# A change to a kernel

A Trainium2 kernel in raw Bass. Each change is traced through the code before it is run; then its result is given, and at the end why.

## The inputs

From the reference program:

~~~python
kernel_name = 'mk_vit_tower_d2_tok_img1024_r4_d8ce14'
~~~

The reference program's inputs, by name, type and shape:

~~~text
x: float32 [16, 3, 96, 96]
L0_tok_W_lin: float32 [256, 768]
L0_tok_b_lin: float32 [256]
L0_tok_class_token: float32 [1, 1, 256]
L0_tok_position_embeddings: float32 [1, 37, 256]
L0_attn_w_q: float32 [256, 1024]
L0_attn_w_k: float32 [256, 1024]
L0_attn_w_v: float32 [256, 1024]
L0_attn_w_o: float32 [1024, 256]
L0_attn_rel_bias_table: float32 [32, 16]
L0_ffn_router_w: float32 [7, 256]
L0_ffn_w_gate: float32 [7, 256, 1024]
L0_ffn_w_up: float32 [7, 256, 1024]
L0_ffn_w_down: float32 [7, 1024, 256]
L0_ffn_sw_gate: float32 [1, 256, 1024]
L0_ffn_sw_up: float32 [1, 256, 1024]
L0_ffn_sw_down: float32 [1, 1024, 256]
L1_attn_W_delta: float32 [256, 256]
L1_attn_b_delta: float32 [256]
L1_attn_W_value: float32 [256, 256]
L1_attn_b_value: float32 [256]
L1_ffn_W_r: float32 [256, 256]
L1_ffn_W_k: float32 [256, 256]
L1_ffn_W_v: float32 [256, 256]
L1_ffn_mu_r: float32 [256]
L1_ffn_mu_k: float32 [256]
~~~

## The kernel

This version passes the check below. Parts that the changes do not touch are left out, as marked.

~~~python
import math
from contextlib import ExitStack
import numpy as np
import concourse.bass as bass
from concourse import mybir
F32 = mybir.dt.float32
F32R = mybir.dt.float32r
ACT = mybir.ActivationFunctionType
ALU = mybir.AluOpType
AX = mybir.AxisListType
P = 128
B = 16
# ... lines 13 to 15 left out
T = NP + 1
N = B * T
D = 256
KD = D // P
FP = 3 * PATCH * PATCH
KF = FP // P
HEADS = 16
# ... lines 23 to 26 left out
REL = 2 * T - 1
MR = 48
# ... lines 29 to 33 left out
NC = N // C
BC = B // C
NPC = BC * NP
PAIRS = B // 2
# ... lines 38 to 71 left out
def pat(a, off, *dims):
    return bass.AP(a.tensor, a.offset + off, [list(a.ap[0])] + [list(d) for d in dims])
def vit_tower(nc, blocks, par, const, table, w_q, w_k, w_v, w_o, w_gate, w_up, w_down, w_l1, out):
    ctx = ExitStack()
    with ctx:
# ... lines 77 to 82 left out
        hT = sb("hT", KD * N)
# ... lines 84 to 97 left out
        ones = sb("ones_over_d", P)
        zero = sb("zeros", P)
        blank = sb("blank_rows", 2 * D)
        small = sb("small", 24)
# ... lines 102 to 107 left out
        brows = nc.dram_tensor("bias_rows", (HEADS, MR * REL), F32).ap()
# ... lines 109 to 158 left out
        XW = B * (T + 1)
# ... lines 160 to 170 left out
        r1 = L1W + 4 * KD * N
        assert rx + (E + 2) * R + TT * D <= r1 and E * N <= rx + E * R
        rcb = cb[:, CB_R:CB]
        comb, count = vreg[:, r1:r1 + 40], vreg[:, r1 + 40:r1 + 41]
        row_f, tok_w = vreg[:, r1 + 41:r1 + 51], vreg[:, r1 + 56:r1 + 66]
        L1AT = (HID // 2, HID + HID // 2, W1 + HID // 2, W1 + HID + HID // 2)
        def last_w(i, k, m):
            o = (L1AT[i] if i < 4 else 2 * W1 + KH // 2 * D) + k * D + m * P
            return ws[:, o:o + P]
        tmp = [vreg[:, o:o + KD * N] for o in [L1W + k * KD * N for k in range(4)] + [0, KD * N]]
        silu_k, prod_k = ptb[:, 2 * NC:4 * NC], sreg[:, 4 * G:4 * G + 2 * NC]
        silu_b, prod_b, wprod_b = (sreg[:, k * 2 * NC:(k + 1) * 2 * NC] for k in range(3))
        route = sreg[:, 4 * G + 2 * NC:3072]
        ex, sel = route[:, 0:35], route[:, 265:305]
        bias_t = ptb[0:HEADS, 0:REL]
        cbe = ptb[:, 0:N]
        ident = cb[:, CB_ID:CB_ID + P]
        XT = [(0, 4, 4, 0), (4, 8, 7, 0), (8, 10, 7, 0)]
        assert XT[-1][1] == TT * KD
        LG0, POS0, TOT0 = 0, 48, 88
        def route_bank(t):
            return 7 if t < TA else 6
        count_i = ctx.enter_context(nc.sbuf_tensor("count_i", [P, 1], mybir.dt.int32))
# ... lines 194 to 200 stand in the diff
            "d_zero d_rows d_x1 d_x2 xt_mm xt_ok sel_set pos_mm count_set rows_set acc_ok "
            "g_mm g_silu g_mul g_hi g_lo xg_mm g_xh g_xl g_y y_ok r_scaled mixed spread_mm hot_ok slot_ok yw_hi yw_lo merged "
            "b_mm b_silu b_mul b_hi b_lo b_dn "
            "rt_mm rt_shift rt_exp dve_chain comb_set cb_mm cb_ev "
            "up_lo dn0_hi dn0_lo gu_mm silu_ok gate_mul "
            "weighted cbe_set hid_hi hid_lo dn_mm moe_mm ra_mm ra_sig "
            "mix_mul mixr_mul mix_ok rk_mm r_sig k_relu k_sq vv_mm gated out_ok out0_ok").split()}
        d_patch = [sem(f"d_patch{i}") for i in range(KF)]
        d_late = [sem(f"d_late{i}") for i in range(C)]
        d_vm = [sem(f"d_vm{i}") for i in range(C)]
        d_w = [sem(f"d_w{i}") for i in range(3)]
        w_hi = [sem(f"w_hi{i}") for i in range(3)]
        w_lo = [sem(f"w_lo{i}") for i in range(3)]
        HALVES = ("g0", "u0", "g1", "u1")
        PARTS = HALVES + ("dn",)
        d_e = {n: sem(f"d_{n}") for n in PARTS}
        hi_e = {n: sem(f"hi_{n}") for n in PARTS}
        lo_e = {n: sem(f"lo_{n}") for n in PARTS}
        d_y = [sem(f"d_y{i}") for i in range(2)]
        d_back = [sem(f"d_back{t}") for t in range(TT)]
        def bank(k, cols=512, off=0):
            return ps[:, k, off:off + cols]
        def slot_rows(a, e, n=1):
# ... lines 224 to 256 left out
        def mean_bank(L, c):
            if L == 2:
                return bank(4 + 2 * c, NC)
            if (L, c) == (0, 1):
                return bank(7, NC)
            return bank(6, NC, P) if L == 1 and c == 1 else bank(2 * c, NC)
# ... lines 263 to 268 left out
        def rows_of(a, c, m):
            return a[:, m * N + c * NC:m * N + (c + 1) * NC]
        block = ctx.enter_context(nc.Block())
        @block.sync
        def _(sp):
            for k in range(KF):
                r = slice(k * FB, (k + 1) * FB)
                sp.dma_start(vreg[:, r], blocks[:, r]).then_inc(d_patch[k], 16)
            sp.dma_start(pb[:], par).then_inc(s["d_par"], 16)
            for i in range(C):
                r = slice(KF * FB + i * KF // C * NPC, KF * FB + (i + 1) * KF // C * NPC)
                sp.dma_start(vreg[:, r], blocks[:, r]).then_inc(d_late[i], 16)
            sp.dma_start(cb[:, 0:CB_ID], const[:, 0:CB_ID]).then_inc(s["d_bias_in"], 16)
            sp.dma_start(tb[0:BUCKETS, :], table).then_inc(s["d_bias_in"], 16)
            def gather_tokens(g, *pieces):
                at = 0
                for o, n in pieces:
                    sp.dma_start(pat(xv, 2 * KD * P * (g - 3) + at, [P, 2 * KD], [1, n]).bitcast(F32),
                                 pat(xs[:], o, [NT, 2 * KD], [1, n]).bitcast(F32)).then_inc(s["d_xv"], 16)
                    at += n
            def part(p):
                return ws[:, p * W1:(p + 1) * W1]
            def rows(w, k):
                return w.rearrange("(k p) n -> p k n", p=P)
            sp.dma_start(part(2).rearrange("p (k n) -> p k n", k=KD), rows(w_v, KD)).then_inc(d_w[2], 16)
            sp.dma_start(part(1).rearrange("p (k n) -> p k n", k=KD), rows(w_k, KD)).then_inc(d_w[1], 16)
            sp.dma_start(part(0).rearrange("p (k n) -> p k n", k=KD), rows(w_q, KD)).then_inc(d_w[0], 16)
# ... lines 296 to 303 stand in the diff
                             bass.AP(brows.tensor, brows.offset + T - 1, [[REL - 1, MR], [MR * REL, HEADS], [1, T]])
                             ).then_inc(s["d_bias"], 16)
            sp.wait_ge(w_lo[2], 1)
            sp.wait_ge(s["up_lo"], 1)
            sp.wait_ge(s["v_mm"], 1)
            sp.dma_start(part(2).rearrange("p (k n) -> p k n", k=HP), rows(w_o, HP)).then_inc(d_w[2], 16)
            def evicted(g):
                sp.wait_ge(s["v_ev_act"], g + 1)
                sp.wait_ge(s["v_ev_dve"], g + 1)
            def move(c, pair, to, rows):
                sp.dma_start(v_all[to:to + rows.shape[0], pair * INNER:(pair + 1) * INNER], rows).then_inc(d_vm[c], 16)
            def evicted_rows(g, r0, n):
                return v_rows_of(V_PAIR[g], r0, n) if V_PAIR[g] is not None else sq[r0:r0 + n, 0:INNER]
            def move_torn(g, i):
                r = torn(i)
                move(1, 6, r.start, evicted_rows(g, 3 * T, r.stop - r.start))
            evicted(0)
            move(0, 1, 0, evicted_rows(0, T, MR))
            evicted(1)
            move(0, 2, VR - MR, evicted_rows(1, T2 - MR, MR))
            sp.wait_ge(s["ln_lo"], 2)
            gather_tokens(3, (3 * T, 2 * T), (8 * T, T), (TORN * T + torn(2).start, T - torn(2).start))
            gather_tokens(4, (13 * T, 3 * T), (TORN * T + torn(1).start, GIVEN))
            sp.wait_ge(s["gap_set"], 4)
            evicted(2)
            move(1, 4, VR - MR, evicted_rows(2, T2 - MR, MR))
            move_torn(2, 0)
            evicted(3)
            move(0, 1, T2, evicted_rows(3, 0, MR))
            move(0, 2, 0, evicted_rows(3, T, MR))
            move(1, 4, 0, evicted_rows(3, T2, MR))
# ... lines 335 to 337 left out
            move(1, 6, VR - MR, evicted_rows(4, T2 - MR, MR))
# ... lines 339 to 359 left out
            sp.wait_ge(s["const_set"], 7)
# ... lines 361 to 410 left out
            def send(m0, m1, c):
                sp.dma_start(out.rearrange("(m p) n -> p m n", p=P)[:, m0:m1, c * NC:(c + 1) * NC],
                             chunk(tmp[5], c)[:, m0:m1, :]).then_inc(s["d_out"], 16)
# ... lines 414 to 421 left out
        def _(pool):
            g = nc.gpsimd
            g.memset(zero[:], 0.0).then_inc(s["const_set"], 1)
            g.memset(ones[:], 1.0 / D).then_inc(s["const_set"], 1)
            g.memset(eps[:], EPS).then_inc(s["const_set"], 1)
            for a in (xnf, xh, xl):
                g.memset(pat(a[:], N, [NT, KD], [1, NT - N]).bitcast(F32), 0.0).then_inc(s["const_set"], 1)
            g.memset(bias[0:QR, :], 0.0).then_inc(s["gap_set"], 1)
            g.memset(sreg[0:QR, 0:3 * SC], 0.0).then_inc(s["gap_set"], 1)
            g.memset(blank[0:SP, :], 0.0).then_inc(s["const_set"], 1)
            for pair in (PPC + 1, PPC + 2):
                g.memset(v_all[0:VR, pair * INNER:(pair + 1) * INNER], 0.0).then_inc(s["gap_set"], 1)
            def sum_tokens(L, c):
                pool.wait_ge(s["h_ready"], 4 * L + 2 * c + KD)
                g.tensor_tensor(rows_of(sq, c, 0), rows_of(hT, c, 0), rows_of(hT, c, 1), ALU.add).then_inc(s["stat_sum"], 1)
            def sum_squares(L, c):
                pool.wait_ge(s["ln_sq"], centred(L, c) + 1)
                g.tensor_tensor(rows_of(sq, c, 0), rows_of(sq, c, 0), rows_of(sq, c, 1), ALU.add).then_inc(s["stat_sum"], 1)
# ... lines 440 to 462 left out
            for t in range(2 * HP + 1):
# ... lines 464 to 468 left out
                if t >= 1:
# ... lines 470 to 472 left out
                    g.tensor_tensor(sc, sc, pat(stat[0:QR, :], (u % 3) * 24 + 16, [1, 8], [0, T]),
                                    ALU.mult).then_inc(s["normed"], 1)
# ... lines 475 to 518 left out
            with pool.Else():
                def dense_expert(e):
                    def weigh(u):
                        pool.wait_ge(s["gate_mul"], e * 16 + (u + 1 - BACK))
                        pool.wait_ge(s["hid_lo"], e * 16 + (u - 1 - BACK))
                        g.tensor_tensor(wprod_b[:, (u % 2) * NC:(u % 2 + 1) * NC],
                                        prod_b[:, (u % 2) * NC:(u % 2 + 1) * NC],
                                        cbe[:, (u // 8) * NC:(u // 8 + 1) * NC], ALU.mult).then_inc(s["weighted"], 1)
# ... lines 527 to 550 left out
                g.memset(small[:, 16:17], 0.0).then_inc(s["xg_mm"], E - 1)
# ... lines 552 to 555 left out
            for c in range(C):
                for m in range(KD):
                    pool.wait_ge(s["ln_xn"], 8 + 2 * c + m)
                    g.tensor_scalar(pat(tmp[4], m * N + c * NC, [T, BC], [1, T]),
                                    pat(xnf[:], m * XW + c * BC * (T + 1), [T + 1, BC], [1, T]),
                                    small[:, 4 + m:5 + m], None, ALU.mult).then_inc(s["mixr_mul"], 1)
            for i, (m, c) in enumerate(MC[:3]):
                r = slice(m * N + c * NC, m * N + (c + 1) * NC)
                pool.wait_ge(s["gated"], i + 1)
                g.tensor_tensor(tmp[5][:, r], hT[:, r], tmp[2][:, r], ALU.add).then_inc(s["out0_ok"], 1)
        @block.scalar
        def _(act):
# ... lines 568 to 578 left out
            for k in range(FULL, KF):
                act.wait_ge(d_patch[k], 16)
                a.activation(wh[:, k * D:(k + 1) * D], wlin_s(k), ACT.Copy).then_inc(s["tok_hi"], 1)
                a.activation(patch_h[:, patch_at(k, 0)], patch_s(k, 0), ACT.Copy).then_inc(s["tok_hi"], 1)
            for k in range(FULL, KF):
                act.wait_ge(d_late[k // (KF // C)], 16)
                a.activation(patch_h[:, patch_at(k, 1)], patch_s(k, 1), ACT.Copy).then_inc(s["tok_hi"], 1)
            def preload(func, j):
                a.activation(small[:, 8 + j:9 + j], eps[:, 0:1], func)
            def square(L, c):
                if (L, c) in FINE:
                    for m in range(KD):
                        act.wait_ge(s["ln_xc"], centred(L, c) + m + 1)
                        a.activation(rows_of(sq, c, m), rows_of(xc, c, m), ACT.Square).then_inc(s["ln_sq"], 1)
                else:
                    act.wait_ge(s["ln_xc"], centred(L, c) + 1)
                    a.activation(chunk(sq[:], c), chunk(xc[:], c), ACT.Square).then_inc(s["ln_sq"], 1)
# ... lines 596 to 607 left out
            act.wait_ge(s["const_set"], 6)
            square(0, 0)
# ... lines 610 to 614 left out
            act.wait_ge(s["tok_mm"], 4)
# ... lines 616 to 618 left out
            square(0, 1)
# ... lines 620 to 674 left out
            square(1, 0)
# ... lines 676 to 697 left out
            for u in range(FRONT):
                silu(0, u)
                if u == 0:
                    shared_high(0)
                    square(1, 1)
# ... lines 703 to 761 left out
            with act.If(act.value_load(count_i[0:1, 0:1]) <= HELD):
# ... lines 763 to 820 left out
                square(2, 0)
                back_high(3)
            with act.Else():
# ... lines 824 to 840 left out
                square(2, 0)
            def sigmoid_tables():
                a.preload_act_table_set("sigmoid_and_others")
            def delta(c, m):
# ... lines 845 to 847 left out
                a.activation(tmp[0][:, r], bank(4 + i, NC), ACT.Sigmoid,
                             bias=pb[:, PB_BD + m:PB_BD + m + 1]).then_inc(s["ra_sig"], 1)
                act.wait_ge(s["ra_sig"], 2 * i + 1)
                a.activation(tmp[2][:, r], tmp[0][:, r], ACT.Copy, scale=-1.0, bias=1.0).then_inc(s["ra_sig"], 1)
            def previous(c, m):
                act.wait_ge(s["ln_xn"], 8 + 2 * c + m)
                a.activation(pat(tmp[1], m * N + c * NC, [T, BC], [1, T]),
                             pat(xnf[:], m * XW + c * BC * (T + 1), [T + 1, BC], [1, T]),
                             ACT.Copy, scale=small[:, 6 + m:7 + m]).then_inc(s["mix_mul"], 1)
            def relu_first(c):
                act.wait_ge(s["rk_mm"], 4 * c + 2)
                a.activation(chunk(tmp[1], c), pat(bank(2 * c), 0, [512, KD], [1, NC]),
                             ACT.Relu).then_inc(s["k_relu"], 1)
            def receptance(c):
                for m in range(KD):
                    i = KD * c + m
                    act.wait_ge(s["rk_mm"], 4 * c + 3 + m)
                    a.activation(tmp[0][:, m * N + c * NC:m * N + (c + 1) * NC], bank(4 + i, NC),
                                 ACT.Sigmoid).then_inc(s["r_sig"], 1)
            log_exp_tables()
            root(2, 0)
            sigmoid_tables()
            delta(0, 0)
            square(2, 1)
            log_exp_tables()
            root(2, 1)
            sigmoid_tables()
# ... lines 875 to 882 stand in the diff
            previous(0, 1)
            root(3, 1)
            previous(1, 0)
            previous(1, 1)
            relu_first(0)
            sigmoid_tables()
            receptance(0)
            relu_first(1)
            receptance(1)
        @block.vector
        def _(dve):
            v = nc.vector
            chain = [0]
            def link(ins):
                chain[0] += 1
                ins.then_inc(s["dve_chain"], 1)
                dve.wait_ge(s["dve_chain"], chain[0])
            def sub(o, x, hi):
                return v.tensor_tensor(o, x, hi.bitcast(F32), ALU.subtract)
            def columns_low(p, h, ready):
                dve.wait_ge(w_hi[p], ready)
                sub(columns(wl, p, h), columns(ws, p, h), columns(wh, p, h)).then_inc(w_lo[p], 1)
            def patch_low(k, c, split):
                dve.wait_ge(s["tok_hi"], split)
                sub(patch_l[:, patch_at(k, c)], patch_s(k, c), patch_h[:, patch_at(k, c)]).then_inc(s["tok_lo"], 1)
            SPLIT0 = 2 * (KF - FULL)
            for k in range(FULL, KF):
                r = slice(k * D, (k + 1) * D)
                dve.wait_ge(s["tok_hi"], 2 * (k - FULL) + 1)
                sub(wl[:, r], wlin_s(k), wh[:, r]).then_inc(s["tok_lo"], 1)
                patch_low(k, 0, 2 * (k - FULL) + 2)
            dve.wait_ge(s["d_par"], 16)
# ... lines 915 to 921 stand in the diff
                v.scalar_tensor_tensor(out=pat(hT[:], m * N + c * NC + 1, [T, BC], [1, NP]),
                                       in0=bank(4 + i, NPC).rearrange("p (b n) -> p b n", b=BC),
                                       scalar=pb[:, PB_BLIN + m:PB_BLIN + m + 1],
                                       in1=pat(pb[:], PB_POS + m * T + 1, [0, BC], [1, NP]),
                                       op0=ALU.add, op1=ALU.add).then_inc(s["h_ready"], 1)
            def centre(L, c):
                dve.wait_ge(s["ln_mean"], 2 * L + c + 1)
                if (L, c) in FINE:
                    for m in range(KD):
                        v.tensor_tensor(rows_of(xc, c, m), rows_of(hT, c, m), mean_bank(L, c),
                                        ALU.subtract).then_inc(s["ln_xc"], 1)
                else:
                    v.tensor_tensor(chunk(xc[:], c), chunk(hT[:], c), pat(mean_bank(L, c), 0, [0, KD], [1, NC]),
                                    ALU.subtract).then_inc(s["ln_xc"], 1)
            def normal(L, c):
                dve.wait_ge(s["ln_rs"], 2 * L + c + 1)
                if (L, c) in FINE:
                    for m in range(KD):
                        v.tensor_tensor(xnf[:, m * NT + c * NC:m * NT + (c + 1) * NC], rows_of(xc, c, m),
                                        rstd[:, c * NC:(c + 1) * NC], ALU.mult).then_inc(s["ln_xn"], 1)
                else:
                    v.tensor_tensor(chunk(xnf[:], c, NT), chunk(xc[:], c), pat(rstd[:], c * NC, [0, KD], [1, NC]),
                                    ALU.mult).then_inc(s["ln_xn"], 1)
# ... lines 945 to 948 left out
                dve.wait_ge(s["v_mm"], 2 * g + 2)
                v.tensor_copy(v_half(g, 1), ps[0:V_ROWS[g], v_bank(g, 1), :]).then_inc(s["v_ev_dve"], 1)
            embedded(0)
            embedded(1)
            patch_low(FULL, 1, SPLIT0 + 1)
            patch_low(FULL + 1, 1, SPLIT0 + 2)
            centre(0, 0)
            patch_low(FULL + 2, 1, SPLIT0 + 3)
            patch_low(FULL + 3, 1, SPLIT0 + 4)
            columns_low(2, 1, 1)
            dve.wait_ge(s["bias_mm"], 1)
            v.tensor_copy(bias_t, bank(5, REL)[0:HEADS, :]).then_inc(s["bias_ev"], 1)
            normal(0, 0)
            embedded(2)
            embedded(3)
            low(0, 0)
            columns_low(1, 0, 1)
            centre(0, 1)
            columns_low(0, 0, 1)
            v_evac(0)
            normal(0, 1)
            v_evac(1)
            low(0, 1)
# ... lines 972 to 978 stand in the diff
                    hp = t // 2
                    dve.wait_ge(s["sc_mm"], t + 1)
                    if t >= 3:
                        dve.wait_ge(s["pt_mm"], t - 2)
                    v.tensor_tensor(pat(sreg[0:QR, :], (t % 3) * SC, [4 * T2, 2], [T2, 4], [1, T]),
                                    pat(ps[0:QR, 0, :], 0, [512, 2], [T, 4], [1, T]),
                                    pat(bias[0:QR, :], 2 * hp * T, [T, 2], [0, 4], [1, T]),
                                    ALU.add).then_inc(s["sc_ev"], 1)
                    dve.wait_ge(s["sc_ev"], t + 1)
                    v.tensor_reduce(stat[0:QR, (t % 3) * 24:(t % 3) * 24 + 8], tiles8(t),
                                    AX.X, ALU.max).then_inc(s["maxed"], 1)
                if t >= 3:
                    u = t - 3
                    hp, c = u // 2, u % 2
                    dve.wait_ge(s["ctx_hi"], u + 1)
                    sub(context_of(ctx_l, hp, c), context_banks(), context_of(ctx_h, hp, c)).then_inc(s["ctx_lo"], 1)
                if 1 <= t <= 2 * HP:
                    u = t - 1
                    sm, rc = (stat[0:QR, (u % 3) * 24 + 8 * k:(u % 3) * 24 + 8 * k + 8] for k in (1, 2))
                    dve.wait_ge(s["expd"], u + 1)
                    v.tensor_reduce(sm, tiles8(u), AX.X, ALU.add).then_inc(s["summed"], 1)
                    dve.wait_ge(s["summed"], u + 1)
                    v.reciprocal(rc, sm).then_inc(s["recip"], 1)
# ... lines 1002 to 1009 left out
            def add_attention(i):
# ... lines 1011 to 1013 left out
                v.tensor_tensor(hT[:, r], hT[:, r], bank(6 - 2 * c + m, NC), ALU.add).then_inc(s["h_ready"], 1)
# ... lines 1015 to 1039 left out
            def rank_experts(t0, t1):
# ... lines 1041 to 1046 left out
                link(v.tensor_tensor(pat(eq, 0, *three), pat(eq, 0, *three),
                                     pat(cb[:], CB_TRI, [0, n], [E, E], [1, E]), ALU.mult))
                link(v.tensor_tensor(gt[:, 0:n * 49], gt[:, 0:n * 49], eq[:, 0:n * 49], ALU.add))
                link(v.tensor_reduce(rank[:, r], pat(gt, 0, [E, n * E], [1, E]), AX.X, ALU.add))
                link(v.tensor_scalar(selm[:, r], rank[:, r], 1.5, None, ALU.is_lt))
                v.tensor_tensor(pat(sel, t0 * 8, [8, n], [1, E]), pat(selm, t0 * E, [E, n], [1, E]),
                                pat(rcb, RB_REAL + t0, [1, n], [0, E]), ALU.mult).then_inc(s["sel_set"], 1)
# ... lines 1054 to 1057 left out
            def token_weights():
                dve.wait_ge(s["rt_exp"], 1)
                link(v.tensor_tensor(ex, ex, selm, ALU.mult))
                link(v.tensor_reduce(sm5, pat(ex, 0, [E, TT], [1, E]), AX.X, ALU.add))
                link(v.reciprocal(sm5, sm5))
                v.memset(pat(comb, E, [8, TT]), 1.0).then_inc(s["comb_set"], 1)
                v.tensor_tensor(pat(comb, 0, [8, TT], [1, E]), pat(ex, 0, [E, TT], [1, E]),
                                pat(sm5, 0, [1, TT], [0, E]), ALU.mult).then_inc(s["comb_set"], 1)
            def rows(i, t0, t1):
# ... lines 1067 to 1072 left out
                link(v.tensor_tensor_scan(first, rcb[:, RB_KEEP:RB_SLOT], tot, 0.0, ALU.mult, ALU.add))
                link(v.tensor_tensor(pat(rowb, t0 * E, [E, n], [1, E]),
                                     pat(bank(route_bank(t0)), POS0 + t0 * 8, [8, n], [1, E]),
                                     pat(first, t0, [1, n], [TT + 1, E]), ALU.add))
                for k in range(2):
                    w = v.scalar_tensor_tensor(out=pick[:, k * 35 + t0 * E:k * 35 + t1 * E], in0=rank[:, r],
                                               scalar=float(k), in1=rowb[:, r], op0=ALU.is_equal, op1=ALU.mult)
                link(w)
                for k in range(2):
                    w = v.tensor_reduce(row_f[:, k * TT + t0:k * TT + t1],
                                        pat(pick, k * 35 + t0 * E, [E, n], [1, E]), AX.X, ALU.add)
# ... lines 1084 to 1090 left out
            def late_rows():
                link(v.tensor_scalar(place, pat(rowb, E - 1, [E, TT]), 1.0 / EP, 1.0 - (E - 1) / EP, ALU.mult, ALU.add))
                link(v.tensor_tensor(place, place, pat(selm, E - 1, [E, TT]), ALU.mult))
                link(v.tensor_scalar(place, place, -1.0, None, ALU.add))
            def choice_weights():
                for k in range(2):
                    w = v.scalar_tensor_tensor(out=pat(pick, k * 35, [E, TT], [1, E]), in0=pat(rank, 0, [E, TT], [1, E]),
                                               scalar=float(k), in1=pat(comb, 0, [8, TT], [1, E]),
                                               op0=ALU.is_equal, op1=ALU.mult)
                link(w)
                v.tensor_reduce(tok_w, pat(pick, 0, [E, 2 * TT], [1, E]), AX.X, ALU.add)
            def add_shared(i, done):
                m, c = MC[i]
                r = slice(m * N + c * NC, m * N + (c + 1) * NC)
                v.tensor_tensor(hT[:, r], hT[:, r], bank(4 + i, NC), ALU.add).then_inc(done, 1)
# ... lines 1106 to 1108 left out
            for u in range(FRONT):
# ... lines 1110 to 1114 left out
                v.tensor_tensor(prod_b[:, r], silu_b[:, r], bank(2 * (u % 2) + 1, NC),
                                ALU.mult).then_inc(s["gate_mul"], 1)
# ... lines 1117 to 1151 left out
            def back_mul(i):
# ... lines 1153 to 1157 left out
                v.tensor_tensor(prod_k[:, r], silu_k[:, r], bank(2 * (i % 2) + 1, NC), ALU.mult).then_inc(s["b_mul"], 1)
# ... lines 1159 to 1162 left out
            def weigh(t):
# ... lines 1164 to 1166 left out
                v.scalar_tensor_tensor(out=back0[0:n, o:o + D], in0=back0[0:n, o:o + D],
                                       scalar=tok_w[0:n, t:t + 1], in1=back1[0:n, o:o + D],
                                       op0=ALU.mult, op1=ALU.add).then_inc(s["mixed"], 1)
# ... lines 1170 to 1176 left out
            def dense_expert(e):
                for u in range(16):
# ... lines 1179 to 1181 left out
                    v.tensor_tensor(prod_b[:, r], silu_b[:, r], bank(2 * (u % 2) + 1, NC),
                                    ALU.mult).then_inc(s["gate_mul"], 1)
            link(v.tensor_scalar(small[:, 4:8], pb[:, PB_MUR:PB_MUR + 4], -1.0, 1.0, ALU.mult, ALU.add))
            linked = chain[0]
            with dve.If(dve.value_load(count_i[0:1, 0:1]) <= HELD):
# ... lines 1187 to 1193 left out
                def spread_weights():
                    dve.wait_ge(s["spread_mm"], 2)
                    dve.wait_ge(s["hot_ok"], 1)
                    for st in range(ST):
                        for b, at, c, n0, n1 in SPREAD:
                            w = v.tensor_tensor(sq[:, st * N + c * NC + n0:st * N + c * NC + n1],
                                                hot(st, c, n0, n1).bitcast(F32), bank(b, n1 - n0, at), ALU.mult)
                    w.then_inc(s["slot_ok"], 1)
                    dve.wait_ge(s["slot_ok"], 1)
                def gathered_expert(e):
                    x, final = e - 1, e == E
                    def gate(i):
                        dve.wait_ge(s["g_silu"], x * 4 + (i + 1))
                        v.tensor_tensor(pat(prod_g, (i % 2) * G, [SLOTS, 2], [1, SLOTS]),
                                        pat(silu_g, (i % 2) * G, [SLOTS, 2], [1, SLOTS]),
                                        pat(bank(2 * (i % 2)), SLOTS, [512, 2], [1, SLOTS]),
                                        ALU.mult).then_inc(s["g_mul"], 1)
# ... lines 1211 to 1231 left out
                    if final:
                        v.tensor_reduce(slot_w, pat(sq[:], 0, [N, ST], [1, N]), AX.X, ALU.add).then_inc(s["slot_ok"], 1)
# ... lines 1234 to 1238 left out
                    if final:
                        dve.wait_ge(s["slot_ok"], 2)
                        for st in range(ST):
                            dve.wait_ge(s["yw_hi"], st + 1)
                            r = slice(st * D, (st + 1) * D)
                            v.scalar_tensor_tensor(out=yw_l[0:SP, r], in0=bank(4 + st, D)[0:SP, :],
                                                   scalar=slot_w[0:SP, st:st + 1],
                                                   in1=yw_h[0:SP, r].bitcast(F32), op0=ALU.mult,
# ... lines 1247 to 1263 left out
                def add_merged(m, c):
                    r = slice(m * N + c * NC, m * N + (c + 1) * NC)
                    v.tensor_tensor(hT[:, r], hT[:, r], bank(4 + 2 * c + m, NC), ALU.add).then_inc(s["h_ready"], 1)
# ... lines 1267 to 1285 left out
            with dve.Else():
# ... lines 1287 to 1306 left out
                piece_low("g0", NX)
                dve.wait_ge(s["moe_mm"], KD)
                add_shared(0, s["h_ready"])
                add_shared(1, s["h_ready"])
                back()
                centre(2, 0)
                normal(2, 0)
                dve.wait_ge(s["b_dn"], BACK + 1)
                add_shared(2, s["h_ready"])
                add_shared(3, s["h_ready"])
            def mark(ins):
                chain[0] += 1
                ins.then_inc(s["dve_chain"], 1)
                return chain[0]
            def inject(c, m):
                i = KD * c + m
                r = slice(m * N + c * NC, m * N + (c + 1) * NC)
                dve.wait_ge(s["ra_sig"], 2 * i + 2)
                v.memset(pat(tmp[2], m * N + c * NC, [T, BC]), 0.0)
                dve.wait_ge(s["ra_mm"], 2 * i + 2)
                return mark(v.scalar_tensor_tensor(out=tmp[1][:, r], in0=bank(i, NC),
                                                   scalar=pb[:, PB_BV + m:PB_BV + m + 1],
                                                   in1=tmp[0][:, r], op0=ALU.add, op1=ALU.mult))
            def state(c, m, injected):
# ... lines 1331 to 1336 stand in the diff
                v.tensor_tensor(hT[:, r], hT[:, r], tmp[3][:, r], ALU.add).then_inc(s["h_ready"], 1)
            def normal_spread(c):
                dve.wait_ge(s["ln_rs"], 7 + c)
                for m in range(KD):
                    v.tensor_tensor(pat(xnf[:], m * XW + c * BC * (T + 1) + 1, [T + 1, BC], [1, T]),
                                    pat(xc[:], m * N + c * NC, [T, BC], [1, T]),
                                    pat(rstd[:], c * NC, [T, BC], [1, T]), ALU.mult).then_inc(s["ln_xn"], 1)
            def mix(c, k, m):
                j = 2 * k + m
                dve.wait_ge(s["ln_xn"], 8 + 2 * c + m)
                dve.wait_ge(s["mix_mul"] if k else s["mixr_mul"], 2 * c + m + 1)
                v.scalar_tensor_tensor(out=pat(tmp[2 + k], m * N + c * NC, [T, BC], [1, T]),
                                       in0=pat(xnf[:], m * XW + c * BC * (T + 1) + 1, [T + 1, BC], [1, T]),
                                       scalar=pb[:, PB_MUR + j:PB_MUR + j + 1],
                                       in1=pat(tmp[(4, 1)[k]], m * N + c * NC, [T, BC], [1, T]),
                                       op0=ALU.mult, op1=ALU.add).then_inc(s["mix_ok"], 1)
            def relu_square(c):
                dve.wait_ge(s["k_relu"], c + 1)
                dve.wait_ge(s["mix_ok"], 4 * c + 4)
                v.tensor_tensor(chunk(tmp[4], c), chunk(tmp[1], c), chunk(tmp[1], c), ALU.mult).then_inc(s["k_sq"], 1)
# ... lines 1357 to 1365 stand in the diff
            v.memset(pat(xnf[:], 0, [T + 1, KD * B]), 0.0)
            add_state(1, 1, scan11)
            normal_spread(0)
            centre(3, 1)
            mix(0, 1, 0)
            mix(0, 0, 0)
            mix(0, 1, 1)
            mix(0, 0, 1)
            normal_spread(1)
            mix(1, 1, 0)
            mix(1, 1, 1)
            mix(1, 0, 0)
            mix(1, 0, 1)
            relu_square(0)
            relu_square(1)
            for i, (m, c) in enumerate(MC):
                r = slice(m * N + c * NC, m * N + (c + 1) * NC)
                dve.wait_ge(s["r_sig"], i + 1)
                dve.wait_ge(s["vv_mm"], i + 1)
                w = v.tensor_tensor(tmp[2][:, r], tmp[0][:, r], bank(i, NC), ALU.mult)
                if i < 3:
                    w.then_inc(s["gated"], 1)
                else:
                    link(w)
                    v.tensor_tensor(tmp[5][:, r], hT[:, r], tmp[2][:, r], ALU.add).then_inc(s["out_ok"], 1)
        @block.tensor
        def _(pe):
            mm = nc.tensor.matmul
            def three(o, a_h, a_l, b_h, b_l, start, stop):
                mm(o, a_h, b_h, start=start, stop=False)
                mm(o, a_h, b_l, start=False, stop=False)
                return mm(o, a_l, b_h, start=False, stop=stop)
            def keep_clock(n, b=3):
                for _ in range(n):
                    mm(bank(b, P), zero[:], zero[:], start=True, stop=True)
            pe.wait_ge(s["const_set"], 1)
            keep_clock(9)
            def mean(L, c):
                if (L, c) in SUM_MEAN:
                    pe.wait_ge(s["stat_sum"], SUM_MEAN.index((L, c)) + 1)
                    mm(mean_bank(L, c), ones[:], rows_of(sq, c, 0), start=True, stop=True).then_inc(s["ln_mean"], 1)
                    return
                for k in range(KD):
                    pe.wait_ge(s["h_ready"], 4 * L + 2 * c + (k + 1 if (L, c) in FINE else KD))
# ... lines 1410 to 1415 stand in the diff
                    mm(var_bank(L, c), ones[:], rows_of(sq, c, 0), start=True, stop=True).then_inc(s["ln_var"], 1)
                    return
                for k in range(KD):
                    pe.wait_ge(s["ln_sq"], centred(L, c) + (k if (L, c) in FINE else 0) + 1)
                    w = mm(var_bank(L, c), ones[:], sq[:, k * N + c * NC:k * N + (c + 1) * NC],
                           start=(k == 0), stop=(k == KD - 1))
                w.then_inc(s["ln_var"], 1)
            def embed(k, c):
                for m in range(KD):
                    o = bank(4 + KD * c + m, NPC)
                    if k < FULL:
                        mm(o, wlin_s(k)[:, m * P:(m + 1) * P], patch_s(k, c), start=(k == 0), stop=False)
                    else:
                        w_ = slice(k * D + m * P, k * D + (m + 1) * P)
                        w = three(o, wh[:, w_], wl[:, w_], patch_h[:, patch_at(k, c)], patch_l[:, patch_at(k, c)],
                                  False, k == KF - 1)
                        if k == KF - 1:
                            w.then_inc(s["tok_mm"], 1)
            for k in range(KF):
                if k < FULL:
                    pe.wait_ge(d_patch[k], 16)
                else:
                    pe.wait_ge(s["tok_lo"], 2 * (k - FULL) + 2)
                embed(k, 0)
# ... lines 1440 to 1446 stand in the diff
                pe.wait_ge(s["tok_lo"], 2 * (KF - FULL) + k - FULL + 1)
                embed(k, 1)
                if k == FULL:
                    variance(0, 0)
                    pe.wait_ge(s["d_bias_in"], 32)
                    mm(ps[0:HEADS, 5, 0:REL], tb[0:BUCKETS, :], cb[0:BUCKETS, CB_OH:CB_OH + REL],
                       start=True, stop=True).then_inc(s["bias_mm"], 1)
            def value_full(g, n):
                for k in range(KD):
                    o = k * NT + V_FIRST[g] * T
                    w = mm(ps[0:V_ROWS[g], v_bank(g, n), :], xnf[:, o:o + V_ROWS[g]],
                           ws[:, 2 * W1 + k * INNER + n * 512:2 * W1 + k * INNER + (n + 1) * 512],
                           start=(k == 0), stop=(k == KD - 1))
                w.then_inc(s["v_mm"], 1)
            def value(g, n):
                if g >= 2:
                    pe.wait_ge(s["v_ev_act"] if n == 0 else s["v_ev_dve"], g)
                for k in range(KD):
                    x_h, x_l = v_tokens(g, k)
                    w_ = slice(2 * W1 + k * INNER + n * 512, 2 * W1 + k * INNER + (n + 1) * 512)
                    w = three(ps[0:V_ROWS[g], v_bank(g, n), :], x_h, x_l, wh[:, w_], wl[:, w_], k == 0, k == KD - 1)
                w.then_inc(s["v_mm"], 1)
            pe.wait_ge(d_w[2], 16)
            pe.wait_ge(s["ln_xn"], 1)
            value_full(0, 0)
            mean(0, 1)
# ... lines 1473 to 1479 left out
            pe.wait_ge(s["bias_ev"], 1)
# ... lines 1481 to 1509 left out
            for t in range(2 * HP + 2):
                if t < 2 * HP:
# ... lines 1512 to 1516 left out
                    for jb in range(4):
                        for a_, hd in ((0, 0), (0, 1), (1, 0), (1, 1)):
                            i = image(half, jb // 2, jb % 2, a_)
                            r = slice(64 * hd, 64 * hd + 64)
                            w = mm(ps[RT * a_:RT * a_ + T, hd, jb * T:(jb + 1) * T],
# ... lines 1522 to 1538 left out
                if t + 2 < 2 * HP:
# ... lines 1540 to 1544 left out
                    if t == 0:
                        for g in (2, 3):
                            if g == 3:
                                pe.wait_ge(s["d_xv"], 80)
# ... lines 1549 to 1556 left out
                if t >= 2:
# ... lines 1558 to 1563 left out
                    for j, a_ in ((0, 0), (0, 1), (1, 0), (1, 1)):
                        vo = (4 * half + 2 * j + a_) * INNER + hp * P
                        for b, hd in ((0, 0), (0, 1), (1, 0), (1, 1)):
                            po = (u % 2) * NC + (2 * hd + j) * T2 + a_ * T
                            k_ = slice(RT * b, RT * b + T + b * (T2 - RT))
                            w = mm(ps[64 * hd:64 * hd + 64, 4 + b, (2 * j + a_) * T:(2 * j + a_ + 1) * T],
# ... lines 1570 to 1577 left out
            mean(1, 0)
# ... lines 1579 to 1604 left out
            def logits(t0, t1, normed):
                pe.wait_ge(s["ln_xn"], normed)
                for t in range(t0, t1):
                    for k in range(KD):
                        w = mm(bank(route_bank(t), E, LG0 + t * 8), xnf[:, k * NT + t * P:k * NT + (t + 1) * P],
# ... lines 1610 to 1622 left out
            def positions(t0, t1, chosen):
                pe.wait_ge(s["sel_set"], chosen)
                b, r = route_bank(t0), slice(t0 * 8, t1 * 8)
                for o, c_ in ((POS0, RB_TRI), (TOT0, RB_ONES)):
                    w = mm(bank(b, (t1 - t0) * 8, o + t0 * 8), rcb[:, c_:c_ + P], sel[:, r], start=True, stop=True)
# ... lines 1628 to 1649 left out
            mean(1, 1)
# ... lines 1651 to 1716 left out
            def full(o, w_i, m, x, o0, width, ready=None):
                for k in range(KD):
                    if ready:
                        pe.wait_ge(s["ln_xn"], ready + k)
                    w = mm(o, last_w(w_i, k, m), x[:, k * width + o0:k * width + o0 + NC],
                           start=(k == 0), stop=(k == KD - 1))
                return w
            def gate(c, w_i, m):
                i = KD * c + m
                if c == 0:
                    pe.wait_ge(s["ln_xn"], 5)
                full(bank(i + 4 * (w_i == 0), NC), w_i, m, xnf, c * NC, NT, ready=6 if c else None).then_inc(s["ra_mm"], 1)
            def project(c, w_i, x, mixed):
                pe.wait_ge(s["mix_ok"], mixed)
                for m in range(KD):
                    b = KD * c + m + (4 if w_i == 2 else 0)
                    full(bank(b, NC), w_i, m, x, c * NC, N).then_inc(s["rk_mm"], 1)
            def values(c):
                pe.wait_ge(s["k_sq"], c + 1)
                for m in range(KD):
                    full(bank(KD * c + m, NC), 4, m, tmp[4], c * NC, N).then_inc(s["vv_mm"], 1)
            def last_layer():
                pe.wait_ge(s["b_mul"], BACK)
                pe.wait_ge(s["d_l1"], 32)
                gate(0, 0, 0)
                mean(2, 1)
                gate(0, 1, 0)
# ... lines 1744 to 1753 stand in the diff
                keep_clock(8, 1)
                variance(3, 1)
                project(0, 3, tmp[3], 3)
                project(0, 2, tmp[2], 4)
                project(1, 3, tmp[3], 6)
                values(0)
                project(1, 2, tmp[2], 8)
                values(1)
            pe.wait_ge(s["count_set"], 1)
            with pe.If(pe.value_load(count_i[0:1, 0:1]) <= HELD):
                def spread(a, first, step):
                    for t in range(TT):
                        n = tokens(t)
                        w = nc.tensor.transpose(bank(4 + t // 4, n, (t % 4) * P),
                                                pat(a[0:n, :], first + t * step, [0, P]), ident[0:n, 0:n])
                    w.then_inc(s["spread_mm"], 1)
                def merge(c, between=lambda: None):
                    pe.wait_ge(s["yw_lo"], ST)
                    pe.wait_ge(s["mixed"], TT if c else 3)
                    for m in range(KD):
                        if m == 1:
                            between()
                        o = 4 + 2 * c + m
                        for st in range(ST):
                            y_ = slice(st * D + m * P, st * D + (m + 1) * P)
                            mm(bank(o, NC), yw_h[0:SP, y_], hot(st, c)[0:SP, :], start=(c == 0 and st == 0), stop=False)
                            mm(bank(o, NC), yw_l[0:SP, y_], hot(st, c)[0:SP, :], start=False, stop=False)
                        t, k0, k1, at = PART[c]
                        mm(bank(o, k1 - k0, at), back0[:, t * D + m * P:t * D + (m + 1) * P], ident[:, k0:k1],
                           start=False, stop=False)
                    for m in range(KD):
                        for i, (t, at) in enumerate(WHOLE[c]):
                            n = tokens(t)
                            w = mm(bank(4 + 2 * c + m, n, at), back0[0:n, t * D + m * P:t * D + (m + 1) * P],
# ... lines 1788 to 1855 left out
                mean(2, 0)
# ... lines 1857 to 1861 left out
            with pe.Else():
# ... lines 1863 to 1866 left out
                for i in range(KD):
                    mm(bank(4 + i, NC), zero[:], xnf[:, 0:NC], start=True, stop=False)
                for e in range(E):
                    if e >= 2:
                        pe.wait_ge(s["cb_ev"], 2 * (e - 1))
                    for t in range(TT):
                        w = mm(ps[:, 2 * (e % 2) + t // 4, (t % 4) * P:(t % 4 + 1) * P],
# ... lines 1874 to 1878 left out
                for i in range(KD):
                    mm(bank(4 + i, P), zero[:], ident, start=False, stop=True).then_inc(s["moe_mm"], 1)
# ... lines 1881 to 1883 left out
                mean(2, 0)
                variance(2, 0)
                last_layer()
def bucket_onehot():
# ... lines 1888 to 1894 left out
    for j in range(REL):
# ... lines 1896 to 1906 left out
def kernel(**inputs):
# ... lines 1908 to 1912 left out
    im = x["x"].reshape(B, 3, GRID, PATCH, GRID, PATCH).transpose(1, 3, 5, 0, 2, 4).reshape(FP, B * NP)
# ... lines 1914 to 1941 left out
    return np.ascontiguousarray(r.results[0]["out_h"].reshape(D, B, T).transpose(1, 2, 0))
~~~

## The check

Each version is built for the chip and then run in the instruction-level simulator with its race detector on. The run must end, and the outputs must be finite and agree with the reference within bounds. A version can fail by a data race, a semaphore race, a deadlock, NaN or inf, wrong values, a read of memory that it has not written, or a refusal by the build. The simulator fills memory that was never written with NaN and refuses most reads of bytes that still belong to an earlier tile.

## Change 1, to the kernel above

~~~diff
--- before.py
+++ after.py
@@ -194,7 +194,7 @@
         row_i = ctx.enter_context(nc.sbuf_tensor("row_i", [P, 2 * TT], mybir.dt.uint32))
         s = {n: sem(n) for n in (
             "d_par d_bias_in d_const d_l1 d_out "
-            "const_set stat_sum gap_set d_xv bias_mm bias_ev d_brows d_bias tok_hi tok_lo tok_mm cls_set h_ready "
+            "const_set stat_sum gap_set d_xv bias_mm bias_ev scanned d_bias tok_hi tok_lo tok_mm old_mean h_ready "
             "ln_mean ln_xc ln_sq ln_var ln_log ln_rs ln_xn ln_hi ln_lo "
             "v_mm v_ev_act v_ev_dve q_mm k_mm q_ev k_ev sc_mm sc_ev maxed shifted expd summed recip normed "
             "pt_mm pt_ev ctx_mm ctx_hi ctx_lo wo_mm "
@@ -296,8 +296,8 @@
             sp.dma_start(cb[:, CB_ID:CB], const[:, CB_ID:CB]).then_inc(s["d_const"], 16)
             sp.wait_ge(s["bias_ev"], 1)
             sp.dma_start(brows.rearrange("h (q r) -> h q r", r=REL),
-                         pat(bias_t, 0, [0, MR], [1, REL])).then_inc(s["d_brows"], 16)
-            sp.wait_ge(s["d_brows"], 16)
+                         pat(bias_t, 0, [0, MR], [1, REL])).then_inc(s["d_bias"], 16)
+            sp.wait_ge(s["d_bias"], 16)
             sp.wait_ge(s["gap_set"], 1)
             for b2 in range(2):
                 sp.dma_start(bias[b2 * RT:b2 * RT + MR, :].rearrange("q (h k) -> q h k", k=T),
@@ -875,8 +875,8 @@
             delta(0, 1)
             delta(1, 0)
             delta(1, 1)
+            square(3, 0)
             log_exp_tables()
-            square(3, 0)
             root(3, 0)
             previous(0, 0)
             square(3, 1)
@@ -915,7 +915,7 @@
             link(v.tensor_tensor(small[:, 0:KD], pb[:, PB_CLS:PB_CLS + KD],
                                  pat(pb[:], PB_POS, [T, KD]), ALU.add))
             v.tensor_copy(pat(hT[:], 0, [N, KD], [T, B]),
-                          pat(small[:], 0, [1, KD], [0, B])).then_inc(s["cls_set"], 1)
+                          pat(small[:], 0, [1, KD], [0, B]))
             def embedded(i):
                 m, c = MC[i]
                 dve.wait_ge(s["tok_mm"], i + 1)
@@ -972,7 +972,7 @@
             dve.wait_ge(s["d_const"], 16)
             v.memset(sel, 0.0).then_inc(s["sel_set"], 1)
             dve.wait_ge(s["sel_set"], 1)
-            dve.wait_ge(s["d_bias"], 32)
+            dve.wait_ge(s["d_bias"], 48)
             dve.wait_ge(s["gap_set"], 2)
             for t in range(2 * HP + 3):
                 if t < 2 * HP:
@@ -1331,6 +1331,14 @@
                 r = slice(m * N + c * NC, m * N + (c + 1) * NC)
                 dve.wait_ge(s["dve_chain"], injected)
                 return mark(v.tensor_tensor_scan(tmp[3][:, r], tmp[2][:, r], tmp[1][:, r], 0.0, ALU.mult, ALU.add))
+            def last_state(injected):
+                r = slice(N, N + NC)
+                dve.wait_ge(s["dve_chain"], injected)
+                v.tensor_tensor_scan(tmp[3][:, r], tmp[2][:, r], tmp[1][:, r], 0.0, ALU.mult, ALU.add
+                                     ).then_inc(s["scanned"], 1)
+                dve.wait_ge(s["scanned"], 1)
+                dve.wait_ge(s["old_mean"], 1)
+                v.tensor_tensor(hT[:, r], hT[:, r], tmp[3][:, r], ALU.add).then_inc(s["h_ready"], 1)
             def add_state(c, m, scanned):
                 r = slice(m * N + c * NC, m * N + (c + 1) * NC)
                 dve.wait_ge(s["dve_chain"], scanned)
@@ -1357,9 +1365,11 @@
             centre(2, 1)
             add_state(0, 0, state(0, 0, inject(0, 0)))
             normal(2, 1)
-            add_state(0, 1, state(0, 1, inject(0, 1)))
-            scan10 = state(1, 0, inject(1, 0))
+            last_state(inject(0, 1))
+            in10 = inject(1, 0)
+            dve.wait_ge(s["h_ready"], 14)
             centre(3, 0)
+            scan10 = state(1, 0, in10)
             in11 = inject(1, 1)
             add_state(1, 0, scan10)
             scan11 = state(1, 1, in11)
@@ -1410,6 +1420,13 @@
                     w = mm(mean_bank(L, c), ones[:], hT[:, k * N + c * NC:k * N + (c + 1) * NC],
                            start=(k == 0), stop=(k == KD - 1))
                 w.then_inc(s["ln_mean"], 1)
+            def old_mean():
+                pe.wait_ge(s["h_ready"], 13)
+                mm(mean_bank(3, 0), ones[:], rows_of(hT, 0, 0), start=True, stop=False)
+                mm(mean_bank(3, 0), ones[:], rows_of(hT, 0, 1), start=False, stop=False).then_inc(s["old_mean"], 1)
+            def state_mean():
+                pe.wait_ge(s["scanned"], 1)
+                mm(mean_bank(3, 0), ones[:], rows_of(tmp[3], 0, 1), start=False, stop=True).then_inc(s["ln_mean"], 1)
             def variance(L, c):
                 if (L, c) in SUM_VAR:
                     pe.wait_ge(s["stat_sum"], len(SUM_MEAN) + SUM_VAR.index((L, c)) + 1)
@@ -1440,7 +1457,6 @@
             pe.wait_ge(d_late[0], 16)
             embed(0, 1)
             pe.wait_ge(s["const_set"], 3)
-            pe.wait_ge(s["cls_set"], 1)
             mean(0, 0)
             embed(1, 1)
             for k in range(FULL, KF):
@@ -1744,10 +1760,11 @@
                 variance(2, 1)
                 gate(0, 0, 1)
                 gate(0, 1, 1)
+                old_mean()
                 gate(1, 0, 0)
                 gate(1, 1, 0)
                 gate(1, 0, 1)
-                mean(3, 0)
+                state_mean()
                 gate(1, 1, 1)
                 variance(3, 0)
                 mean(3, 1)
~~~

### Trace

1. The hunks in order.
 - Names: `d_brows` becomes `scanned`, and `cls_set` becomes `old_mean`. The number of semaphores is unchanged.
 - SP: the DMA that writes `brows` now increments `d_bias`, and SP waits for 16 on it.
 - ACT: `square(3, 0)` moves ahead of `log_exp_tables()`.
 - DVE: the class-token copy into `hT` loses its increment.
 - DVE: the wait on `d_bias` goes from 32 to 48.
 - DVE: new `last_state` scans `tmp[3]` at N..N+NC, then adds into `hT`, using `scanned`, `old_mean` and `h_ready`.
 - DVE: the last-layer order changes, with `in10`, a wait for `h_ready` 14, `centre(3, 0)`, then `scan10`.
 - PE: new `old_mean` and `state_mean`, on `mean_bank(3, 0)`.
 - PE: the `cls_set` wait is removed before `mean(0, 0)`.
 - PE: `old_mean()` follows `gate(0, 1, 1)`, and `state_mean()` replaces `mean(3, 0)`.

2. `d_bias`. Can the SP wait for 16 be met by mixed increments? The loop `for b2 in range(2)` issues its two DMAs after that wait, so only the `brows` write is in flight and 16 means it has landed. The Trainium skill warns that a shared semaphore misleads when two DMAs are in flight; here the first is complete before the second starts. The loop adds 32, for a total of 48. The DVE waits for 48, which needs all sixteen increments of each DMA. The printed code has no other wait on `d_bias`.

3. `square(3, 0)` on ACT. It waits on `ln_xc` from `centre(3, 0)`. It followed `delta(1, 1)` before too; only the table load moved past it. Does Square work with the sigmoid set active? The same kernel runs `square(2, 1)` right after `sigmoid_tables()` and `delta(0, 0)`. The Trainium skill counts square among the 1-ULP cheap functions and says that the back end places a load where a function needs one. `root(3, 0)` still follows `log_exp_tables()`, so the log/exp set is requested before it.

4. Class-token copy. Who orders the write of `pat(hT[:], 0, [N, KD], [T, B])` before PE reads it? `mean(0, 0)` waits on `h_ready` at 1 or 2 before its first matmul. Those increments come from `embedded(0)` and later, which DVE issues after the copy. The Trainium skill describes the DVE queue as strict FIFO, with engine-attached updates firing on completion, so a later DVE increment covers the copy. The printed `inject` depends on the same thing: its `memset` carries no increment and the following marked instruction covers it. The copy covers both m and both c. Sum-based means go through Pool, which waits `4 * L + 2 * c + KD`. The DVE's own `centre(0, c)` reads behind `ln_mean`, which follows `h_ready`. The bytes written by `embedded` start at offset 1 in each T, so they are disjoint. This closes for the printed readers; whether left-out lines name `cls_set` or `d_brows` cannot be seen.

5. Count of `h_ready`. There are 4 increments per layer: 4 after embedding, 8 after attention, 12 after the MoE in either branch. `add_state(0, 0, ...)` makes 13, `last_state` makes 14, `add_state(1, 0)` 15 and `add_state(1, 1)` 16. `mean(3, 1)` needs at most 4*3 + 2 + 2 = 16. `ln_mean`: `state_mean` supplies the single increment that takes it to 7, and `centre(3, 0)` waits 2*3 + 0 + 1 = 7.

6. Arithmetic of the split mean. `rows_of(hT, 0, 0)` has c=0, m=0, updated at 13. `rows_of(hT, 0, 1)` is N..N+NC, still the old value. `rows_of(tmp[3], 0, 1)` is the scanned state for the same columns. The sum is new m=0 plus old m=1 plus state, times 1/D, equal to the former mean apart from rounding. The operands: `zero` is multiplied with `xnf` in the Else branch, `xnf` and `tmp[3]` both run against `last_w`, and `ones` comes from the same `sb` call form as `zero`. `tmp[3]` as the moving operand therefore fits.

7. Is bank 0 free at `old_mean`? `mean_bank(3, 0)` falls to `bank(2 * c, NC)`, bank 0. `gate(0, 1, 0)` left its result there, and `inject(0, 0)` reads it. `pe.wait_ge(s["h_ready"], 13)` follows `add_state(0, 0, state(0, 0, inject(0, 0)))`, so the read has finished. ACT `delta` reads `bank(4 + i, NC)`, elsewhere.

8. Does another start hit bank 0 while the group is open? Between the halves: `gate(1, 0, 0)` uses bank 6, `gate(1, 1, 0)` bank 2, `gate(1, 0, 1)` bank 7. Then `state_mean` adds with start=False into bank 0. The has_written bits set by the first half remain. DVE meanwhile reads bank 1 in `inject(0, 1)` and bank 2 in `inject(1, 0)`, so no same-bank collision arises. `centre(3, 0)` reads bank 0 only after `ln_mean` 7. `project(0, 3, ...)` reuses bank 0 only after `mix_ok` 3, later on DVE.

9. `last_state` hazards. Scan inputs: `dve_chain` at `injected` covers `tmp[1]` and the memset of `tmp[2]`. The add reads `tmp[3]` after `scanned` 1. It overwrites `hT` that PE read in `old_mean`; the increment is on the second matmul, and matmuls complete in order, so both reads are done. `state_mean` and the DVE add both only read `tmp[3]`. The next writer of those bytes is `mix(0, 1, 1)`, after `centre(3, 0)` waited for `ln_mean` 7, hence after the matmul. `centre(3, 0)` reads the freshly added `hT`: `state_mean` waits only for `scanned`, so `ln_mean` does not cover the add, but `dve.wait_ge(s["h_ready"], 14)` does.

10. Chain numbers. Let `inject(0, 1)` mark n. `last_state` waits n and marks nothing. `in10` is n+1, `scan10` waits n+1 and marks n+2, `in11` is n+3, `add_state(1, 0)` waits n+2, and `scan11` waits n+3 and marks n+4. Every marked instruction increments once, so the final `link(w)` agrees. Moving `scan10` after `centre(3, 0)` touches `tmp` at c=1 against `xc` and `hT` at c=0, which are disjoint.

11. Is there a cycle? PE stops in `old_mean` for 13. DVE needs `ln_mean` 6 (`mean(2, 1)`, earlier on PE), `ra_mm` 2 (both earlier) and `ra_sig` 2 from `delta(0, 0)`, which sits ahead of `square(2, 1)` on ACT. So 13 arrives. `variance(2, 1)` is already past, so `root(2, 1)`, `normal(2, 1)` and `ln_xn` 6 and 7 follow, opening `gate(1, 0, 0)`. `inject(0, 1)` needs `ra_mm` 4, before `old_mean`, and `ra_sig` 4 from `delta(0, 1)`. `last_state` needs `old_mean` 1, whose inputs are met. `inject(1, 0)` needs `ra_mm` 6, reached by `gate(1, 1, 0)`, ahead of `state_mean`. `state_mean` needs `scanned` 1, earlier on DVE. `inject(1, 1)` needs `ra_mm` 8 from `gate(1, 1, 1)`, which does not wait for it. ACT `square(3, 0)` waits for `centre(3, 0)`, which needs only `delta(0, 1)` and `delta(1, 0)`, both earlier on ACT. Nothing closes a loop.

12. Variance bank for (3, 0) is in left-out lines. `variance(3, 0)` still runs after `gate(1, 1, 1)` and behind `square(3, 0)`, and `inject(1, 0)` still precedes `centre(3, 0)`, so its PSUM reads keep their former order. Both MoE branches of PE call `last_layer()`, while the DVE part stands after its Else, so `scanned` and `old_mean` are met in either branch.

13. Weighing: no printed line yields a fault. The riskiest new access is the `hT` add in `last_state` beside the split mean; `dve.wait_ge(s["old_mean"], 1)` protects PE's old read and `dve.wait_ge(s["h_ready"], 14)` protects the DVE's new read. The residual risk is a use of a removed semaphore name in unseen lines and the detector's treatment of the uncounted class copy. The forecast is a pass.

Verdict before the run: it passes the check (chance of passing: 90 in 100).

### Result

The version passed the check.

## Why change 1 passed

A near version failed with a data race:

~~~text
RaceCondition: Single-core race (core 0)
READ(hT) without proper synchronization with prior op WRITE(hT) which is DVE instruction #335, but this READ is only synchronized with DVE instructions through #334.
Prior Instruction I-2703 : DVE TensorTensor wait:S[old_mean]>=1 out=[dt.float32@hT_set+592:[[1184, 128], [1, 296]]] in=[dt.float32@hT_set+592:[[1184, 128], [1, 296]], dt.float32@v_region_set+6704:[[8192, 128], [1, 296]]] op=AluOpType.add  update:S[h_ready]++1
[cut]
~~~

From that version to this one:

~~~diff
--- before.py
+++ after.py
@@ -1368,4 +1368,5 @@
             last_state(inject(0, 1))
             in10 = inject(1, 0)
+            dve.wait_ge(s["h_ready"], 14)
             centre(3, 0)
             scan10 = state(1, 0, in10)
~~~

The easiest place to break is `centre(3, 0)` on DVE, which reads `hT` for c=0, m=0 and m=1. `last_state` adds the scanned state into the m=1 part. The mean for that chunk no longer waits for this add: `state_mean` waits only for `scanned` 1, the scan before it. So `centre`'s wait for `ln_mean` 7 says nothing about the add. `dve.wait_ge(s["h_ready"], 14)` does: `h_ready` is 12 after the MoE, `add_state(0, 0, ...)` gives 13, and the add gives 14.

The near version lacks just that line. Its message names the prior write as the TensorTensor on `hT_set+592` that waits for `old_mean` and increments `h_ready`, DVE #335; the read was synchronised only through #334, likely the scan. The reader is not named; likely it is `centre(3, 0)`. The deciding rule comes from the message: program order on DVE does not order a read after an earlier write, a wait or an explicit drain must cover it. The Trainium skill agrees that a same-engine read-after-write needs a semaphore, though its measurements say one intervening DVE op also removes the stale read, and `inject(1, 0)` stands between here. The chip was not run.

PE's read of the old m=1 values is guarded by `dve.wait_ge(s["old_mean"], 1)`.

The trace in hindsight. The forecast was right. Step 9 decided it: it notes that `ln_mean` does not cover the add and closes this with the wait for `h_ready` 14. Step 11 has one false clause: `centre(3, 0)` "needs only `delta(0, 1)` and `delta(1, 0)`". It also needs `ln_mean` 7 and `h_ready` 14, and through DVE order `delta(0, 0)` and `root(2, 1)`; the ACT ones are also earlier on ACT, so the conclusion stands. The other recounts hold: `d_bias` 48, `h_ready` 13 to 16, banks 0, 6, 2 and 7, and chain n to n+4. The pass settles, for the checker, the uncounted class copy in step 4 and the removed names. Steps 4 and 12 rested partly on left-out lines.

To carry over. When a mean is split so that its semaphore no longer waits for the final add into a buffer, check that for every reader that used that semaphore as cover a wait or an explicit drain covers the add, even on the engine that made the write.
